# A first whole DLRM tower in raw Bass: indirect-gather and one-hot lookups, per-sample Gram products, pair extraction and a three-layer MLP, pipelined over eight chunks with hand-written semaphores

A Trainium2 kernel in raw Bass, reviewed for correctness before it was run.

## The reference

~~~python
import numpy as np
import jax
import jax.numpy as jnp
def _softmax(x, axis=-1):
    return jax.nn.softmax(x, axis=axis)
def _gelu(x):
    return jax.nn.gelu(x, approximate=True)
def _silu(x):
    return jax.nn.silu(x)
def _sigmoid(x):
    return jax.nn.sigmoid(x)
def _layernorm(x, axis=-1, eps=1e-05):
    m = jnp.mean(x, axis=axis, keepdims=True)
    v = jnp.var(x, axis=axis, keepdims=True)
    return (x - m) / jnp.sqrt(v + eps)
def _scatter_add(tgt, idx, src, axis=0):
    return tgt.at[idx].add(src)
def _segment_sum(src, seg, n):
    return jax.ops.segment_sum(src, seg, n)
kernel_name = 'mk_dlrm_tower_d1_rec_r8_4ed4d6'
def setup_inputs(seed: int=0):
    np.random.seed(seed)
    _w = jnp.asarray
    def _rec_inputs():
        import jax
        import jax.numpy as jnp
        _tk = jax.random.key(seed)
        ids = jnp.stack([jax.random.randint(jax.random.fold_in(_tk, 200 + f), (2048,), 0, v, jnp.int32) for f, v in enumerate([12500, 1000, 1250, 1000, 1000, 1000, 1000, 12500, 12500, 125000, 1000, 1250, 1000, 12500, 1000, 1250, 1000, 1000, 12500, 12500, 1000, 12500, 12500, 1000, 1250, 1000])], axis=1)
        tbl_0 = 0.05 * jax.random.normal(jax.random.fold_in(_tk, 500 + 0), (12500, 128), jnp.float32)
        tbl_1 = 0.05 * jax.random.normal(jax.random.fold_in(_tk, 500 + 1), (1000, 128), jnp.float32)
        tbl_2 = 0.05 * jax.random.normal(jax.random.fold_in(_tk, 500 + 2), (1250, 128), jnp.float32)
        tbl_3 = 0.05 * jax.random.normal(jax.random.fold_in(_tk, 500 + 3), (1000, 128), jnp.float32)
        tbl_4 = 0.05 * jax.random.normal(jax.random.fold_in(_tk, 500 + 4), (1000, 128), jnp.float32)
        tbl_5 = 0.05 * jax.random.normal(jax.random.fold_in(_tk, 500 + 5), (1000, 128), jnp.float32)
        tbl_6 = 0.05 * jax.random.normal(jax.random.fold_in(_tk, 500 + 6), (1000, 128), jnp.float32)
        tbl_7 = 0.05 * jax.random.normal(jax.random.fold_in(_tk, 500 + 7), (12500, 128), jnp.float32)
        tbl_8 = 0.05 * jax.random.normal(jax.random.fold_in(_tk, 500 + 8), (12500, 128), jnp.float32)
        tbl_9 = 0.05 * jax.random.normal(jax.random.fold_in(_tk, 500 + 9), (125000, 128), jnp.float32)
        tbl_10 = 0.05 * jax.random.normal(jax.random.fold_in(_tk, 500 + 10), (1000, 128), jnp.float32)
        tbl_11 = 0.05 * jax.random.normal(jax.random.fold_in(_tk, 500 + 11), (1250, 128), jnp.float32)
        tbl_12 = 0.05 * jax.random.normal(jax.random.fold_in(_tk, 500 + 12), (1000, 128), jnp.float32)
        tbl_13 = 0.05 * jax.random.normal(jax.random.fold_in(_tk, 500 + 13), (12500, 128), jnp.float32)
        tbl_14 = 0.05 * jax.random.normal(jax.random.fold_in(_tk, 500 + 14), (1000, 128), jnp.float32)
        tbl_15 = 0.05 * jax.random.normal(jax.random.fold_in(_tk, 500 + 15), (1250, 128), jnp.float32)
        tbl_16 = 0.05 * jax.random.normal(jax.random.fold_in(_tk, 500 + 16), (1000, 128), jnp.float32)
        tbl_17 = 0.05 * jax.random.normal(jax.random.fold_in(_tk, 500 + 17), (1000, 128), jnp.float32)
        tbl_18 = 0.05 * jax.random.normal(jax.random.fold_in(_tk, 500 + 18), (12500, 128), jnp.float32)
        tbl_19 = 0.05 * jax.random.normal(jax.random.fold_in(_tk, 500 + 19), (12500, 128), jnp.float32)
        tbl_20 = 0.05 * jax.random.normal(jax.random.fold_in(_tk, 500 + 20), (1000, 128), jnp.float32)
        tbl_21 = 0.05 * jax.random.normal(jax.random.fold_in(_tk, 500 + 21), (12500, 128), jnp.float32)
        tbl_22 = 0.05 * jax.random.normal(jax.random.fold_in(_tk, 500 + 22), (12500, 128), jnp.float32)
        tbl_23 = 0.05 * jax.random.normal(jax.random.fold_in(_tk, 500 + 23), (1000, 128), jnp.float32)
        tbl_24 = 0.05 * jax.random.normal(jax.random.fold_in(_tk, 500 + 24), (1250, 128), jnp.float32)
        tbl_25 = 0.05 * jax.random.normal(jax.random.fold_in(_tk, 500 + 25), (1000, 128), jnp.float32)
        _rk = jax.random.fold_in(_tk, 7)
        r_dense_features = -0.000520686 + 1.00062 * jax.random.normal(jax.random.fold_in(_rk, 101), (2048, 128), jnp.float32)
        W_top1 = 0.0405887 * jax.random.normal(jax.random.fold_in(_tk, 801), (607, 512), jnp.float32)
        W_top2 = 0.0441942 * jax.random.normal(jax.random.fold_in(_tk, 802), (512, 256), jnp.float32)
        W_top3 = 0.0625 * jax.random.normal(jax.random.fold_in(_tk, 803), (256, 1), jnp.float32)
        b_top1 = jnp.zeros((512,), jnp.float32)
        b_top2 = jnp.zeros((256,), jnp.float32)
        return (r_dense_features, ids, tbl_0, tbl_1, tbl_2, tbl_3, tbl_4, tbl_5, tbl_6, tbl_7, tbl_8, tbl_9, tbl_10, tbl_11, tbl_12, tbl_13, tbl_14, tbl_15, tbl_16, tbl_17, tbl_18, tbl_19, tbl_20, tbl_21, tbl_22, tbl_23, tbl_24, tbl_25, W_top1, b_top1, W_top2, b_top2, W_top3)
    r_dense_features, ids, tbl_0, tbl_1, tbl_2, tbl_3, tbl_4, tbl_5, tbl_6, tbl_7, tbl_8, tbl_9, tbl_10, tbl_11, tbl_12, tbl_13, tbl_14, tbl_15, tbl_16, tbl_17, tbl_18, tbl_19, tbl_20, tbl_21, tbl_22, tbl_23, tbl_24, tbl_25, W_top1, b_top1, W_top2, b_top2, W_top3 = _rec_inputs()
    def _L0_rec_setup():
        import jax, jax.numpy as jnp
        import numpy as np
        B, F, D = (2048, 26, 128)
        key = jax.random.key(seed)
        k1, k2 = jax.random.split(key)
        dense_features = jax.random.normal(k1, (B, D), dtype=jnp.float32)
        sparse_values = jax.random.normal(k2, (B, F, D), dtype=jnp.float32)
        return {'dense_features': dense_features, 'sparse_values': sparse_values}
    _L0_rec_all = _L0_rec_setup()
    _L0_rec_in = {k: v for k, v in _L0_rec_all.items() if k in ()}
    del _L0_rec_all
    return {'r_dense_features': r_dense_features, 'ids': ids, 'tbl_0': tbl_0, 'tbl_1': tbl_1, 'tbl_2': tbl_2, 'tbl_3': tbl_3, 'tbl_4': tbl_4, 'tbl_5': tbl_5, 'tbl_6': tbl_6, 'tbl_7': tbl_7, 'tbl_8': tbl_8, 'tbl_9': tbl_9, 'tbl_10': tbl_10, 'tbl_11': tbl_11, 'tbl_12': tbl_12, 'tbl_13': tbl_13, 'tbl_14': tbl_14, 'tbl_15': tbl_15, 'tbl_16': tbl_16, 'tbl_17': tbl_17, 'tbl_18': tbl_18, 'tbl_19': tbl_19, 'tbl_20': tbl_20, 'tbl_21': tbl_21, 'tbl_22': tbl_22, 'tbl_23': tbl_23, 'tbl_24': tbl_24, 'tbl_25': tbl_25, 'W_top1': W_top1, 'b_top1': b_top1, 'W_top2': W_top2, 'b_top2': b_top2, 'W_top3': W_top3}
def reference(r_dense_features, ids, tbl_0, tbl_1, tbl_2, tbl_3, tbl_4, tbl_5, tbl_6, tbl_7, tbl_8, tbl_9, tbl_10, tbl_11, tbl_12, tbl_13, tbl_14, tbl_15, tbl_16, tbl_17, tbl_18, tbl_19, tbl_20, tbl_21, tbl_22, tbl_23, tbl_24, tbl_25, W_top1, b_top1, W_top2, b_top2, W_top3):
    import jax
    import jax.numpy as jnp
    def _L0_rec_ref(dense_features, sparse_values):
        import jax, jax.numpy as jnp
        import numpy as np
        B, F, D = (2048, 26, 128)
        sd = jnp.einsum('bfd,bd->bf', sparse_values, dense_features)
        ss = jnp.einsum('bfd,bgd->bfg', sparse_values, sparse_values)
        iu, ju = jnp.triu_indices(F, k=1)
        pairs = ss[:, iu, ju]
        return jnp.concatenate([dense_features, sd, pairs], axis=1)
    e = jnp.stack([tbl_0[ids[:, 0]], tbl_1[ids[:, 1]], tbl_2[ids[:, 2]], tbl_3[ids[:, 3]], tbl_4[ids[:, 4]], tbl_5[ids[:, 5]], tbl_6[ids[:, 6]], tbl_7[ids[:, 7]], tbl_8[ids[:, 8]], tbl_9[ids[:, 9]], tbl_10[ids[:, 10]], tbl_11[ids[:, 11]], tbl_12[ids[:, 12]], tbl_13[ids[:, 13]], tbl_14[ids[:, 14]], tbl_15[ids[:, 15]], tbl_16[ids[:, 16]], tbl_17[ids[:, 17]], tbl_18[ids[:, 18]], tbl_19[ids[:, 19]], tbl_20[ids[:, 20]], tbl_21[ids[:, 21]], tbl_22[ids[:, 22]], tbl_23[ids[:, 23]], tbl_24[ids[:, 24]], tbl_25[ids[:, 25]]], axis=1)
    z = _L0_rec_ref(r_dense_features, e)
    z = z.reshape(z.shape[0], -1)
    h = jnp.concatenate([z, r_dense_features], axis=1)
    h = jnp.maximum(h @ W_top1 + b_top1, 0.0)
    h = jnp.maximum(h @ W_top2 + b_top2, 0.0)
    y = h @ W_top3
    return y
_drawn_inputs = setup_inputs
def setup_inputs(seed=0):
    import zlib
    import numpy as np
    out = dict(_drawn_inputs(seed))
    spreads = {'b_top1': (0.0, 0.1), 'b_top2': (0.0, 0.1)}
    factors = {}
    for name, (base, spread) in spreads.items():
        noise = np.random.default_rng([zlib.crc32(name.encode()), seed]).standard_normal(out[name].shape)
        drawn = base * np.exp(spread * noise) if base else spread * noise
        out[name] = jnp.asarray(drawn.astype(out[name].dtype))
    for name, factor in factors.items():
        out[name] = (out[name] * factor).astype(out[name].dtype)
    return out
~~~

## The kernel

A first version; none has passed the check yet.

The kernel handles 2048 samples in eight chunks of 256, as a pipeline in which phase p looks up chunk p, forms Gram products for chunk p-1, and runs pair extraction and the MLP for chunk p-2. Twenty tables are read by indirect DMA and transposed on TensorE. Six 1000-row tables stay in SBUF as float32r high and low parts and are looked up by one-hot matmuls. The two uses of the dense features in the first layer are folded into one weight block. ACT, DVE and PE each run two peeled phases, a loop over phase pairs and two drain phases, with counting semaphores throughout.

~~~python
from contextlib import ExitStack
import concourse.bass as bass
from concourse import mybir
B, F, D = 2048, 26, 128
H1, H2 = 512, 256
NPAIR = F * (F - 1) // 2
ONE_HOT = (1, 3, 4, 5, 6, 10)
ROWS = 1000
GATHERED = tuple(f for f in range(F) if f not in ONE_HOT)
NO, NG = len(ONE_HOT), len(GATHERED)
CH = 256
NCH = B // CH
TILES = CH // 128
GROUPS = CH // 4
FW = F + 1
KT = 8
KP = ROWS // KT
SPLIT = KP // 16 * 16
OH_SLOTS = NO // 2
TR_SLOTS = NG // 2
SLOTS = OH_SLOTS + TR_SLOTS
OH_AT = tuple(1 + 4 * i for i in range(OH_SLOTS))
TR_AT = tuple(j for j in range(SLOTS) if j not in OH_AT)
STEPS = 16
G_BANKS = 4
G_GROUPS = GROUPS // G_BANKS
A_BANKS = -(-F // 4)
Z_TILES = ((0, 128), (128, 128), (256, F + NPAIR - 256))
A_USES = A_BANKS + len(Z_TILES)
Z_STEP = A_BANKS + 1
L1_STEP = Z_STEP + len(Z_TILES)
L2_STEP = L1_STEP + 3
M_USES = 4
def pair_offset(i):
    return F + i * (F - 1) - i * (i - 1) // 2
def wait(eng, sem, value):
    if not isinstance(value, int) or value > 0:
        eng.wait_ge(sem, value)
def dlrm_tower(nc, dense_t, ids_gather, ids_one_hot, tables, w1, b1, w2, b2, w3, out):
    f32, f32r, i32 = mybir.dt.float32, mybir.dt.float32r, mybir.dt.int32
    ALU, ACT = mybir.AluOpType, mybir.ActivationFunctionType
    ctx = ExitStack()
    with ctx:
        def sb(name, shape, dt=f32):
            return ctx.enter_context(nc.sbuf_tensor(name, shape, dt))
        def banks(name, n):
            return [ctx.enter_context(nc.psum_tensor(f"{name}{i}", [128, 512], f32)) for i in range(n)]
        def sem(name):
            return ctx.enter_context(nc.semaphore(name))
        ident = sb("ident", [128, 128])
        first_row = sb("first_row", [128, 1])
        table = sb("table", [128, KT, D])
        table_hi = sb("table_hi", [128, NO, KT, D], f32r)
        table_lo = sb("table_lo", [128, NO, KT, D], f32r)
        idx = [sb(f"idx{i}", [128, TILES * NG], i32) for i in range(2)]
        rows = sb("rows", [128, TR_SLOTS, 2, TILES, D])
        idb = [sb(f"idb{i}", [128, NO, CH], i32) for i in range(2)]
        one_hot = [sb(f"one_hot{i}", [128, KT, CH], f32r) for i in range(2)]
        xt = sb("xt", [128, B])
        et = [sb(f"et{i}", [128, CH * FW + 32 - FW]) for i in range(2)]
        gram = [sb(f"gram{i}", [128, GROUPS * F]) for i in range(2)]
        z = sb("z", [128, 4, F + NPAIR])
        zt = sb("zt", [128, len(Z_TILES), CH])
        h1 = sb("h1", [128, H1 // 128, CH])
        h2 = sb("h2", [128, H2 // 128, CH])
        y = [sb(f"y{i}", [1, CH]) for i in range(2)]
        w1x = sb("w1x", [128, H1])
        w1x2 = sb("w1x2", [128, H1])
        w1z = sb("w1z", [128, len(Z_TILES), H1])
        w2s = sb("w2s", [128, H1 // 128, H2])
        w3s = sb("w3s", [128, H2 // 128])
        b1s = sb("b1s", [128, H1 // 128])
        b2s = sb("b2s", [128, H2 // 128])
        et_ps = banks("et_ps", 2)
        g_ps = banks("g_ps", 2)
        a_ps = banks("a_ps", 2)
        m_ps = banks("m_ps", 2)
        idx_in = [sem(f"idx_in{i}") for i in range(2)]
        idb_in = [sem(f"idb_in{i}") for i in range(2)]
        table_in = sem("table_in")
        xt_in = sem("xt_in")
        w_in = sem("w_in")
        consts = sem("consts")
        table_split = sem("table_split")
        table_read = sem("table_read")
        w_ready = sem("w_ready")
        rows_in = [sem(f"rows_in{j}") for j in range(TR_SLOTS)]
        oh_ready = sem("oh_ready")
        oh_used = sem("oh_used")
        et_done = sem("et_done")
        et_copied = sem("et_copied")
        xt_copied = sem("xt_copied")
        g_done = sem("g_done")
        g_copied = sem("g_copied")
        a_done = sem("a_done")
        a_free = sem("a_free")
        m_done = sem("m_done")
        m_free = sem("m_free")
        y_out = [sem(f"y_out{i}") for i in range(2)]
        y_free = sem("y_free")
        waits_apart = sem("waits_apart")
        block = ctx.enter_context(nc.Block())
        def apart(eng):
            eng.sem_inc(waits_apart, 1)
        def phases(eng, phase):
            for p in range(2):
                phase(p, p)
            with eng.Fori(1, NCH // 2) as pair:
                phase(2 * pair, 0)
                phase(2 * pair + 1, 1)
            for p in range(NCH, NCH + 2):
                phase(p, p % 2)
        def lookup(p):
            return not isinstance(p, int) or p < NCH
        def grams(p):
            return not isinstance(p, int) or 1 <= p <= NCH
        def mlp(p):
            return not isinstance(p, int) or p >= 2
        @block.sync
        def _(sp):
            def load_ids(p, par):
                wait(sp, et_done, (p - 2) * SLOTS + TR_AT[-1] + 1)
                sp.dma_start(idx[par][:, :], ids_gather[bass.ds(p, 1), :, :].rearrange("a p n -> (a p) n"))\
                    .then_inc(idx_in[par], 16)
                wait(sp, oh_ready, (p - 1) * NO)
                sp.dma_start(idb[par][:, :, :],
                             ids_one_hot[bass.ds(p, 1), :, :].broadcast_to([128, NO, CH]))\
                    .then_inc(idb_in[par], 16)
            def store(p, par):
                wait(sp, m_free, (p + 1) * M_USES + 2)
                sp.dma_start(out[bass.ds(p, 1), :], y[par][:, :]).then_inc(y_out[par], 16)
                wait(sp, y_out[par], (p - par) * 8 + 16)
                sp.sem_inc(y_free, 1)
            load_ids(0, 0)
            load_ids(1, 1)
            for n, f in enumerate(ONE_HOT):
                wait(sp, table_read, 2 * n)
                src = tables[f].rearrange("(p k) d -> p k d", k=KT)
                sp.dma_start(table[0:SPLIT, :, :], src[0:SPLIT]).then_inc(table_in, 16)
                sp.dma_start(table[SPLIT:KP, :, :], src[SPLIT:KP]).then_inc(table_in, 16)
            with sp.Fori(1, NCH // 2) as pair:
                load_ids(2 * pair, 0)
                load_ids(2 * pair + 1, 1)
                store(2 * pair - 2, 0)
                store(2 * pair - 1, 1)
            for p in range(NCH - 2, NCH):
                store(p, p % 2)
        @block.gpsimd
        def _(pool):
            nc.gpsimd.memset(ident[:, :], 0.0).then_inc(consts, 1)
            nc.gpsimd.iota(first_row[:, :], [[0, 1]], base=0, channel_multiplier=KT,
                           allow_small_or_imprecise_dtypes=True).then_inc(consts, 1)
            for t in et:
                nc.gpsimd.memset(t[:, CH * FW:], 0.0).then_inc(consts, 1)
            pool.wait_ge(consts, 4)
            nc.gpsimd.affine_select(out=ident[:, :], in_=ident[:, :], compare_op=ALU.not_equal, fill=1.0,
                                    base=0, pattern=[[-1, 128]], channel_multiplier=1).then_inc(consts, 1)
            def gathers(p, par):
                wait(pool, idx_in[par], (p - par) * 8 + 16)
                for j in range(TR_SLOTS):
                    wait(pool, et_done, (p - 1) * SLOTS + TR_AT[j] + 1)
                    apart(pool)
                    for n in range(2):
                        for t in range(TILES):
                            k = 2 * j + n
                            i = t * NG + k
                            nc.gpsimd.indirect_dma_start(
                                out=rows[:, j, n, t, :], out_offset=None, in_=tables[GATHERED[k]],
                                in_offset=bass.IndirectOffsetOnAxis(idx[par][:, i:i + 1], 0))\
                                .then_inc(rows_in[j], 16)
            gathers(0, 0)
            gathers(1, 1)
            with pool.Fori(1, NCH // 2) as pair:
                gathers(2 * pair, 0)
                gathers(2 * pair + 1, 1)
        @block.scalar
        def _(act):
            act.sem_inc(m_free, 2)
            act.sem_inc(y_free, 2)
            act.dma_start(xt[:, :], dense_t).then_inc(xt_in, 16)
            act.dma_start(w1x[:, :], w1[0:D, :]).then_inc(w_in, 16)
            act.dma_start(w1x2[:, :], w1[D + F + NPAIR:, :]).then_inc(w_in, 16)
            for k, (at, n) in enumerate(Z_TILES):
                act.dma_start(w1z[0:n, k, :], w1[D + at:D + at + n, :]).then_inc(w_in, 16)
            act.dma_start(w2s[:, :, :], w2.rearrange("(k p) n -> p k n", p=128)).then_inc(w_in, 16)
            act.dma_start(w3s[:, :], w3).then_inc(w_in, 16)
            act.dma_start(b1s[:, :], b1).then_inc(w_in, 16)
            act.dma_start(b2s[:, :], b2).then_inc(w_in, 16)
            act.wait_ge(xt_in, 16)
            act.wait_ge(w_in, 16 * 9)
            def phase(p, par):
                if lookup(p):
                    wait(act, g_done, (p - 1) * G_BANKS)
                    e3 = et[par][:, 0:CH * FW].rearrange("d (b f) -> d b f", f=FW)
                    nc.scalar.copy(e3[:, :, F], xt[:, bass.ds(p * CH, CH)]).then_inc(xt_copied, 1)
                for s in range(STEPS):
                    if grams(p) and s % 4 == 3:
                        bank = s // 4
                        wait(act, g_done, (p - 1) * G_BANKS + bank + 1)
                        n = G_GROUPS * F
                        nc.scalar.copy(gram[1 - par][:, bank * n:(bank + 1) * n], g_ps[bank % 2][:, 0:n])\
                            .then_inc(g_copied, 1)
                    if mlp(p):
                        m0 = (p - 2) * M_USES
                        if s in (L1_STEP, L1_STEP + 1):
                            u = s - L1_STEP
                            wait(act, m_done, m0 + u + 1)
                            for n in range(2):
                                m = 2 * u + n
                                last = nc.scalar.activation(h1[:, m, :], m_ps[u][:, n * CH:(n + 1) * CH], ACT.Relu,
                                                            bias=b1s[:, m:m + 1])
                            last.then_inc(m_free, 1)
                        if s == L2_STEP:
                            wait(act, m_done, m0 + 3)
                            for m in range(2):
                                last = nc.scalar.activation(h2[:, m, :], m_ps[0][:, m * CH:(m + 1) * CH], ACT.Relu,
                                                            bias=b2s[:, m:m + 1])
                            last.then_inc(m_free, 1)
                    if lookup(p) and s < SLOTS:
                        wait(act, et_done, p * SLOTS + s + 1)
                        fs = [GATHERED[2 * TR_AT.index(s) + n] if s in TR_AT else ONE_HOT[2 * OH_AT.index(s) + n]
                              for n in range(2)]
                        dst = e3[:, :, fs[0]:fs[1] + 1:fs[1] - fs[0]].rearrange("d b f -> d f b")
                        src = et_ps[(par * SLOTS + s) % 2][:, :].rearrange("d (f b) -> d f b", f=2)
                        nc.scalar.copy(dst, src).then_inc(et_copied, 1)
                if mlp(p):
                    wait(act, m_done, (p - 2) * M_USES + 4)
                    wait(act, y_free, p - 2 + 1)
                    nc.scalar.copy(y[par][:, :], m_ps[1][0:1, 0:CH]).then_inc(m_free, 1)
            phases(act, phase)
        @block.vector
        def _(dve):
            dve.sem_inc(a_free, 2)
            dve.wait_ge(w_in, 16 * 9)
            nc.vector.tensor_tensor(w1x[:, :], w1x[:, :], w1x2[:, :], ALU.add).then_inc(w_ready, 1)
            for n in range(NO):
                dve.wait_ge(table_in, 32 * (n + 1))
                nc.vector.tensor_copy(table_hi[0:KP, n], table[0:KP]).then_inc(table_read, 1)
                dve.wait_ge(table_read, 2 * n + 1)
                nc.vector.tensor_tensor(table_lo[0:KP, n], table[0:KP], table_hi[0:KP, n].bitcast(f32),
                                        ALU.subtract).then_inc(table_read, 1)
            dve.wait_ge(consts, 5)
            def build(p, par, n):
                i = n // 2
                if n % 2 == 0:
                    wait(dve, oh_used, p * OH_SLOTS + i)
                else:
                    wait(dve, et_done, (p * SLOTS + OH_AT[i - 1] if i else (p - 1) * SLOTS + OH_AT[-1]) + 1)
                for k in range(KT):
                    last = nc.vector.tensor_scalar(one_hot[n % 2][0:KP, k, :], idb[par][0:KP, n, :],
                                                   first_row[0:KP, 0:1], float(k), ALU.subtract, ALU.is_equal)
                last.then_inc(oh_ready, 1)
            def phase(p, par):
                if lookup(p):
                    wait(dve, idb_in[par], (p - par) * 8 + 16)
                for s in range(STEPS):
                    if mlp(p):
                        a0 = (p - 2) * A_USES
                        if s < A_BANKS:
                            wait(dve, a_done, a0 + s + 1)
                            cols = min(4, F - 4 * s)
                            ps = a_ps[s % 2][0:GROUPS, 0:cols * 128].rearrange("g (i q f) -> g i q f", i=cols, q=4)
                            for i in range(4 * s, 4 * s + cols):
                                if i < F - 1:
                                    at = pair_offset(i)
                                    nc.vector.tensor_copy(z[0:GROUPS, :, at:at + F - 1 - i], ps[:, i % 4, :, i + 1:F])
                            nc.vector.tensor_copy(z[0:GROUPS, :, 4 * s:4 * s + cols].rearrange("g q i -> g i q"),
                                                  ps[:, :, :, F]).then_inc(a_free, 1)
                        if Z_STEP <= s < L1_STEP:
                            u = s - Z_STEP
                            n = Z_TILES[u][1]
                            wait(dve, a_done, a0 + A_BANKS + u + 1)
                            nc.vector.tensor_copy(zt[0:n, u, :].rearrange("z (g q) -> z q g", q=4),
                                                  a_ps[(A_BANKS + u) % 2][0:n, 0:CH].rearrange("z (q g) -> z q g", q=4))\
                                .then_inc(a_free, 1)
                    if lookup(p) and s in OH_AT:
                        i = OH_AT.index(s)
                        build(p, par, 2 * i)
                        build(p, par, 2 * i + 1)
            phases(dve, phase)
        @block.tensor
        def _(pe):
            pe.wait_ge(consts, 5)
            pe.wait_ge(w_ready, 1)
            def phase(p, par):
                for s in range(STEPS):
                    if grams(p):
                        bank = s // 4
                        if s == 0:
                            wait(pe, et_copied, p * SLOTS)
                            wait(pe, xt_copied, p)
                        if s % 4 == 0:
                            wait(pe, g_copied, (p - 1) * G_BANKS + bank - 1)
                        e = et[1 - par]
                        for grp in range(s * GROUPS // STEPS, (s + 1) * GROUPS // STEPS):
                            for q in range(4):
                                b, c = (4 * grp + q) * FW, grp % G_GROUPS * F
                                last = nc.tensor.matmul(g_ps[bank % 2][32 * q:32 * q + 32, c:c + F], e[:, b:b + 32],
                                                        e[:, b:b + F], start=True, stop=True)
                        if s % 4 == 3:
                            last.then_inc(g_done, 1)
                    if mlp(p):
                        a0 = (p - 2) * A_USES
                        if s < A_BANKS:
                            if s == 0:
                                wait(pe, g_copied, (p - 1) * G_BANKS)
                            wait(pe, a_free, a0 + s + 1)
                            apart(pe)
                            for i in range(4 * s, min(4 * s + 4, F)):
                                last = nc.tensor.transpose(a_ps[s % 2][0:GROUPS, i % 4 * 128:i % 4 * 128 + 128],
                                                           gram[par][:, i:GROUPS * F:F], ident[:, :])
                            last.then_inc(a_done, 1)
                        if Z_STEP <= s < L1_STEP:
                            u = s - Z_STEP
                            at, n = Z_TILES[u]
                            wait(pe, a_free, a0 + A_BANKS + max(u + 1, 2))
                            apart(pe)
                            for q in range(4):
                                last = nc.tensor.transpose(a_ps[(A_BANKS + u) % 2][0:n, q * GROUPS:(q + 1) * GROUPS],
                                                           z[0:GROUPS, q, at:at + n], ident[0:GROUPS, 0:GROUPS])
                            last.then_inc(a_done, 1)
                        m0 = (p - 2) * M_USES
                        if s in (L1_STEP, L1_STEP + 1):
                            u = s - L1_STEP
                            wait(pe, m_free, m0 + u + 1)
                            wait(pe, a_free, a0 + A_BANKS + len(Z_TILES) + 2)
                            for n in range(2):
                                m = 2 * u + n
                                dst = m_ps[u][:, n * CH:(n + 1) * CH]
                                nc.tensor.matmul(dst, w1x[:, m * 128:(m + 1) * 128], xt[:, bass.ds((p - 2) * CH, CH)],
                                                 start=True, stop=False)
                                for k, (_, rows_k) in enumerate(Z_TILES):
                                    last = nc.tensor.matmul(dst, w1z[0:rows_k, k, m * 128:(m + 1) * 128],
                                                            zt[0:rows_k, k, :], start=False, stop=k == len(Z_TILES) - 1)
                            last.then_inc(m_done, 1)
                        if s == L2_STEP:
                            wait(pe, m_free, m0 + 2 + 2)
                            for m in range(2):
                                for k in range(4):
                                    last = nc.tensor.matmul(m_ps[0][:, m * CH:(m + 1) * CH],
                                                            w2s[:, k, m * 128:(m + 1) * 128], h1[:, k, :],
                                                            start=k == 0, stop=k == 3)
                            last.then_inc(m_done, 1)
                    if lookup(p) and s < SLOTS:
                        ps = et_ps[(par * SLOTS + s) % 2]
                        wait(pe, et_copied, p * SLOTS + s - 1)
                        if s in TR_AT:
                            j = TR_AT.index(s)
                            wait(pe, rows_in[j], (p + 1) * 16 * 2 * TILES)
                            for n in range(2):
                                for t in range(TILES):
                                    last = nc.tensor.transpose(ps[:, n * CH + t * 128:n * CH + (t + 1) * 128],
                                                               rows[:, j, n, t, :], ident[:, :])
                            last.then_inc(et_done, 1)
                        else:
                            for n in range(2):
                                i = 2 * OH_AT.index(s) + n
                                oh = one_hot[n]
                                wait(pe, oh_ready, p * NO + i + 1)
                                for k in range(KT):
                                    for part in (table_hi, table_lo):
                                        last = nc.tensor.matmul(ps[:, n * CH:(n + 1) * CH], part[0:KP, i, k, :],
                                                                oh[0:KP, k, :], start=k == 0 and part is table_hi,
                                                                stop=k == KT - 1 and part is table_lo)
                                last.then_inc((oh_used, et_done)[n], 1)
                if mlp(p):
                    wait(pe, m_free, (p - 2) * M_USES + 3 + 2)
                    for k in range(2):
                        last = nc.tensor.matmul(m_ps[1][0:1, 0:CH], w3s[:, k:k + 1], h2[:, k, :],
                                                start=k == 0, stop=k == 1)
                    last.then_inc(m_done, 1)
            phases(pe, phase)
def kernel(**inputs):
    import numpy as np
    import concourse.bacc as bacc
    from concourse.bass_utils import run_bass_kernel_spmd
    nc = bacc.Bacc("TRN2", target_bir_lowering=False, num_devices=1)
    arrays = {}
    def give(name, a):
        a = np.ascontiguousarray(a)
        arrays[name] = a
        return nc.dram_tensor(name, a.shape, mybir.dt.from_np(a.dtype), kind="ExternalInput").ap()
    ids = np.asarray(inputs["ids"])
    gather = ids[:, list(GATHERED)].reshape(NCH, TILES, 128, NG).transpose(0, 2, 1, 3).reshape(NCH, 128, TILES * NG)
    one_hot = ids[:, list(ONE_HOT)].reshape(NCH, CH, NO).transpose(0, 2, 1)
    args = [
        give("dense_t", np.asarray(inputs["r_dense_features"]).T),
        give("ids_gather", gather),
        give("ids_one_hot", one_hot),
        [give(f"tbl_{f}_in", np.asarray(inputs[f"tbl_{f}"])) for f in range(F)],
        give("w1", np.asarray(inputs["W_top1"])),
        give("b1", np.asarray(inputs["b_top1"]).reshape(H1 // 128, 128).T),
        give("w2", np.asarray(inputs["W_top2"])),
        give("b2", np.asarray(inputs["b_top2"]).reshape(H2 // 128, 128).T),
        give("w3", np.asarray(inputs["W_top3"]).reshape(H2 // 128, 128).T),
    ]
    out = nc.dram_tensor("out", (NCH, CH), mybir.dt.float32, kind="ExternalOutput").ap()
    dlrm_tower(nc, *args, out)
    r = run_bass_kernel_spmd(nc, [arrays], core_ids=[0])
    return r.results[0]["out"].reshape(B, 1)
~~~

## The check

The check is the build for the chip, then a run in the instruction-level simulator with its race detector on. The run must end, and the outputs must be finite and agree with the reference within bounds. The ways it can end:

A. it passes
B. a data race: two accesses to the same memory (SBUF, PSUM or DRAM) that nothing orders, a PSUM bank conflict among them
C. a semaphore race: a wait that different increments can meet, or an increment or clear that is not ordered with a wait and can change what the wait sees
D. deadlock or hang: instructions wait on each other for ever, whether the build finds the cycle, the simulator stops, or the run times out
E. NaN or inf turns up in an output or on the way
F. wrong values: finite, but they differ from the reference by more than the check allows
G. a read of memory that was never written or still holds another tile's data, or an access out of bounds
H. the build refuses the kernel: no space, an operand or instruction that the hardware rules do not allow, or a check of the builder such as low-precision accumulation
I. the chip stops the program with an error

## The review, before the run

**Space.** The SBUF tensors sum to 211,324 bytes per partition. The SBUF page of the Trainium skill gives about 208 KiB usable (212,992 bytes). It fits, with about 1.6 KiB spare. PSUM is 4 x 2 banks, exactly eight.

**PSUM rings.** Each ring has two banks, so use n must wait until use n-2 is drained.
- `et_ps`: `wait(pe, et_copied, p * SLOTS + s - 1)` is n-1 copies. SLOTS is 13, odd, and `(par * SLOTS + s) % 2` keeps parity across chunks.
- `g_ps`: `(p - 1) * G_BANKS + bank - 1` is n-1.
- `a_ps`: `a_free` starts at 2, so `a0 + s + 1` is right. There are ten uses per phase, so parity holds. The z transposes need all seven drains, 2+a0+7 = a0+9, which `A_BANKS + max(u + 1, 2)` gives. L1 needs a0+12 and waits for it.
- `m_ps`: L2 waits m0+4 (both h1 halves) and the last layer m0+5 (h2). Both are right.

**SBUF reuse.**
- `et[par]`: ACT waits `g_done` at (p-1)*4 before any write of phase p.
- `gram`: written as `gram[1 - par]`, read a phase later as `gram[par]`. The `g_done` wait puts rewrites after the old transposes.
- `rows[:, j]`: Pool waits for the previous chunk's slot in `et_done`. PE waits (p+1)*64 for four DMAs of 16.
- `idx`: reloaded after et_done (p-2)*13+13. `idb`: after oh_ready (p-1)*6.
- `one_hot[0]` is guarded by `oh_used` at 3p+i, `one_hot[1]` by the prior one-hot slot in `et_done`.
- `table`: SP waits `table_read` 2n. The DVE read-after-write on `table_hi` has its own wait at 2n+1.
- `z`, `zt`, `h1`, `h2`: each rewrite waits on a later PE increment.
- `y`: `y_free` starts at 2 and SP adds one after each completed store.
- Weights reach PE through DVE's `w_in` wait and `w_ready`; `xt` through `xt_copied`.

**Semaphores.** Multi-DMA waits ask for the full total: `w_in` 144, `table_in` 32(n+1), `rows_in` 64 per chunk. Later DMAs on a semaphore are issued only after the earlier wait has passed. `waits_apart` is never waited on.

**Deadlock.** In each step PE does Grams, MLP work, then lookup. DVE does its copies, then `build`. PE step 1 needs a build that needs only PE's earlier step-1 transposes. SP reaches `load_ids(4)` after `store(1)`, which ends in phase 3 and needs nothing from phase 4. This is slow but not circular.

**Indices.** The last Gram operand ends at 255*27+32 = 6917, the tensor width, and the pad is zeroed. Pair offsets match `triu_indices`; row 26 of each quadrant is the dense product. `zt` restores order 4g+q. `w1` splits as 128 + 351 + 128 = 607. The host layouts of ids, biases and `w3` match their uses.

**PSUM bits.** Accumulation groups run to their stop before another start in that bank. Gram matmuls all use `start=True`; per the PSUM page this clears bits and keeps data.

**Numerics.** High plus low parts nearly restore fp32 table rows, the one-hot values are exact, and the rest is fp32. Row 8p+k is tested as `idb - 8p == k`, exact at these sizes.

**Least trusted.** The build itself. Output slices start at `32 * q`, including partition 96, in fp32. The loop body needs dozens of register-valued waits on each of ACT, DVE and PE. SBUF is nearly full. Multi-instruction groups also rely on `last.then_inc` covering earlier instructions of the same engine. The TensorE page allows column tiles at 0/32/64/96, and ACT and DVE queues are strict FIFO, so none of these shows a concrete fault.

Chances: A 58%, B 8%, C 5%, D 5%, E 1%, F 4%, G 2%, H 15%, I 2%.

Forecast: A

## The result

The version passed the check.

## Why

The run shows that this version passes. No earlier version and no run with a part left out is shown, so the reasons below come from reading the code. Every "would have" is not run.

**Lookup banks.** PE's lookup use number is n = 13p + s. `wait(pe, et_copied, p * SLOTS + s - 1)` asks for n - 1 copies, so use n - 2, the last tenant of that bank, is drained. `(par * SLOTS + s) % 2` picks the same bank as 13p + s because `par` is the parity of p; SLOTS is odd, so the `par` term is needed. Dropping one more from the count could let PE write a bank that ACT is still reading.

**The pair stage.** Each phase uses `a_ps` ten times: seven groups of Gram transposes and three groups of `z` transposes. Ten is even, so the bank choice holds across phases. `a_free` starts at 2. The first `z` transpose waits for a0 + 9, which is all seven DVE drains. A plain `u + 1` in place of `max(u + 1, 2)` would ask for a0 + 8 at u = 0, which is six drains. PE could then read `z` while DVE writes its last dense products, columns 24 and 25, which lie in the first `z` tile. L1 waits for a0 + 12, all ten drains, so `zt` is complete.

**MLP banks.** `m_free` also starts at 2. L2 waits for m0 + 4, so both ReLU groups have filled `h1`. The last layer waits for m0 + 5, so `h2` is filled and both `m_ps` banks are clear of their earlier use.

**Double buffers.** ACT refills `et[par]` only after `wait(act, g_done, (p - 1) * G_BANKS)`, the end of the Gram work that read it. `gram[1 - par]` is read one phase later and rewritten two phases later. That rewrite follows a `g_done` increment which comes after the old transposes on PE.

**DMA counts.** A wait on several transfers always asks for their full total: 64 per chunk on `rows_in[j]`, 32 per table on `table_in`, 144 on `w_in`. The next transfers on a reused semaphore are issued only after something that follows the earlier wait. For `rows_in[j]` that is Pool's `et_done` wait. Without it, a new chunk could overwrite `rows[:, j]` before PE had transposed it.

**No circle.** `load_ids(4)` stands after `store(1)` in SP's code. `store(1)` needs the end of phase 3, and phase 3 needs only ids already loaded by `load_ids(3)`. On PE, each step's pair transposes stand before its lookup, so DVE can reach `build` before PE needs `oh_ready`.

**Values.** Sample 255's stationary operand reaches five columns past the sample data. `nc.gpsimd.memset(t[:, CH * FW:], 0.0)` writes exactly those. Without it the simulator would read unwritten bytes there. DVE's read of `table_hi` waits for `2 * n + 1` before subtracting. `pair_offset` runs from 26 to 350 and follows the `triu` order, and 128 + 351 + 128 = 607 rows of `w1`.

**Space.** The tensors take 211,324 bytes per partition, and the build accepted them.

**Not settled.** The pass does not show how large the error margin is, how much the `table_lo` part contributes, or whether the `waits_apart` increments are needed. Nothing waits on that semaphore. No timing is shown.

## On a chip

The Trainium skill's VectorE page records a trn2 erratum in which high-rate semaphore increments on completion from one engine can deadlock another; this kernel increments from every engine, and a simulator pass does not show how near it comes. How the chip rounds float32r in the one-hot matmuls is settled by nothing shown. No chip run is shown.

## The review in hindsight

The forecast was right. What decided it was putting numbers on each ring: uses per phase, starting credit, and the wait. "The z transposes need all seven drains, 2+a0+7 = a0+9, which `A_BANKS + max(u + 1, 2)` gives" is the best example, because that wait guards `z` as well as a bank. The parity check on 13 and on 10 closed another way for such rings to fail across loop trips.

The deadlock step also used code order: SP reaches `load_ids(4)` after `store(1)`, which needs nothing from phase 4. That is slow but not circular.

Least trust went to the build, with 15% on H. The review itself had the space sum under the limit and the column tiles at allowed positions, so that share rested on general doubts, such as the number of register-valued waits and the small SBUF margin, and not on any line that looked illegal.

The review says "the pad is zeroed" without adding that this is what keeps the last sample's operand from reading unwritten memory. That is an omission, not an error.

## What to carry to other kernels

For a hand-synchronised ring, write down the uses per trip, the starting credit and the wait, and check that use n waits for the drain of the last use of its buffer. Check bank parity across trips as well: with two buffers, an odd number of uses per trip needs the trip's parity in the index, and an even number does not. Where one wait guards both a bank and a tensor built over several steps, take the larger of the two counts. For DMA semaphores, wait for the full total; a safe way, used here, is to issue the next transfers on that semaphore after that wait has passed; the skill's DMA page explains that partial counts say nothing about which bytes have landed.
